# A change to a kernel

A Trainium2 kernel in raw Bass. Each change is traced through the code before it is run; then its result is given, and at the end why.

## The inputs

The reference program's inputs, by name, type and shape:

~~~text
x: float32 [3327, 256]
adj: float32 [3327, 3327]
L0_gnn_W: float32 [512, 256]
L0_gnn_a_w: float32 [256]
L0_gnn_a_b: float32 []
L0_gnn_fc_w: float32 [256, 256]
L0_gnn_fc_b: float32 [256]
L0_ffn_router_w: float32 [64, 256]
L0_ffn_w1: float32 [1024, 256]
L0_ffn_b1: float32 [1024]
L0_ffn_w2: float32 [256, 1024]
L0_ffn_b2: float32 [256]
L1_gnn_W_neigh: float32 [256, 256]
L1_gnn_b_neigh: float32 [256]
L1_gnn_W_self: float32 [256, 256]
L1_gnn_b_self: float32 [256]
L1_ffn_Wg: float32 [256, 8]
L1_ffn_bg: float32 [8]
L1_ffn_W1: float32 [8, 256, 1024]
L1_ffn_b1: float32 [8, 1024]
L1_ffn_W2: float32 [8, 512, 256]
L1_ffn_b2: float32 [8, 256]
~~~

## The kernel

This version passes the check below. Parts that the changes do not touch are left out, as marked.

~~~python
from contextlib import ExitStack
import concourse.bass as bass
from concourse import mybir
ALU = mybir.AluOpType
ACT = mybir.ActivationFunctionType
AX_X = mybir.AxisListType.X
F32 = mybir.dt.float32
F16 = mybir.dt.float16
BF16 = mybir.dt.bfloat16
I32 = mybir.dt.int32
ds = bass.ds
P = 128
N = 3327
T = -(-N // P)
NP = T * P
D = 256
KD = D // P
EPS = 1e-5
ALPHA = 0.2
FAR = float(2 ** 53)
# ... lines 21 to 26 stand in the diff
        eng.wait_ge(sem, value)
def steps(eng, body, first, last, total, unroll=2):
# ... lines 29 to 40 left out
def semaphores(nc, ctx):
    made = []
    def make(name):
        made.append(nc.alloc_semaphore(name))
        return made[-1]
    def give_back():
        nc.clear_and_free_semaphores(made)
        nc.all_engine_barrier()
    ctx.callback(give_back)
    return make
def settled(eng, passed, *waits):
    for sem, count in waits:
# ... lines 53 to 56 left out
        sb = lambda n: ctx.enter_context(nc.sbuf_tensor(f"{name}_{n}", [P, T], F32))
        self.nc, self.stats = nc, stats
        self.sum, self.mean, self.gap, self.gap2, self.m2, self.var_in, self.var, self.std, self.rstd = (
            sb(n) for n in ("sum", "mean", "gap", "gap2", "m2", "var_in", "var", "std", "rstd"))
# ... lines 61 to 66 left out
        step = Chain(dve, self.chain)
# ... lines 68 to 71 left out
        step.count = 3
# ... lines 73 to 76 left out
        step.count = 6
# ... lines 78 to 82 left out
    def normalise(self, h, rows, t):
        return self.nc.vector.tensor_scalar(h, rows, self.mean[:, ds(t, 1)], self.rstd[:, ds(t, 1)],
                                            ALU.subtract, ALU.mult)
class Chain:
    def __init__(self, eng, sem):
        self.eng, self.sem, self.count = eng, sem, 0
# ... lines 89 to 94 left out
        sb = lambda n, s, d=F32: ctx.enter_context(nc.sbuf_tensor(n, s, d))
        sem = semaphores(nc, ctx)
        X, H, S1, S2row, ident = t["X"], t["H"], t["S1"], t["S2row"], t["ident"]
# ... lines 98 to 115 left out
        block = ctx.enter_context(nc.Block())
        xv = dram["x"].rearrange("(t p) d -> p t d", p=P)
        @block.sync
        def _(sp):
            for n, (a, b) in enumerate(XG):
                sp.dma_start(X[:, a:b, :], xv[:, a:b, :]).then_inc(x_in[n], 16)
            sp.dma_start(awb[:, :, :], dram["awb"]).then_inc(w_in, 16)
            sp.dma_start(ab[:, :], dram["ab"]).then_inc(w_in, 16)
            sp.dma_start(ident[:, :], dram["ident"]).then_inc(w_in, 16)
            for u in range(2):
                sp.dma_start(t["adjf"][u][:, :], dram["adj"][u * P:(u + 1) * P, :]).then_inc(t["adj_in0"][u], 16)
            for n in range(len(XG)):
                sp.wait_ge(x_in[n], 16)
            sp.wait_ge(w_in, 64)
        @block.tensor
        def _(pe):
            pe.wait_ge(w_in, 64)
            for k in range(KD):
                mm = nc.tensor.matmul(psU[:, :], awb[:, k, :], WT[:, k, :], start=(k == 0), stop=(k == KD - 1))
            mm.then_inc(u_done, 1)
            pe.wait_ge(ones_set, 1)
            def row(t, u):
                pe.wait_ge(diag_done, t + 1)
                wait(pe, row_copied, t - 1)
                nc.tensor.matmul(psR[:, u, 0:P], ones[:, :], diag[:, t, :], start=True, stop=True).then_inc(row_done, 1)
            steps(pe, row, 2, T, T)
# ... lines 142 to 197 left out
def graph_attention(nc, t, dram):
    with ExitStack() as ctx:
        sb = lambda n, s, d=F32: ctx.enter_context(nc.sbuf_tensor(n, s, d))
        sem = semaphores(nc, ctx)
        X, H, S1, S2row, ident, stats = t["X"], t["H"], t["S1"], t["S2row"], t["ident"], t["stats"]
# ... lines 203 to 222 left out
        ps = lambda n, s: ctx.enter_context(nc.psum_tensor(n, s, F32))
        psT = [ps(f"psT{u}", [P, 8 * P]) for u in range(2)]
# ... lines 225 to 231 stand in the diff
        mask_ready, masked_ready, small, shift_ready = sem("b_mask"), sem("b_masked"), sem("b_small"), sem("b_shift")
        straight_ready, sloped_ready = sem("b_straight"), sem("b_sloped")
# ... lines 234 to 236 left out
        agg_turned, aggT_ready, fc_ready, biased, x_ready = (sem("b_aggt"), sem("b_aggT"), sem("b_fc"),
                                                             sem("b_biased"), sem("b_x"))
        block = ctx.enter_context(nc.Block())
        adjv = dram["adj"].rearrange("(t p) j -> t p j", p=P)
        slots = dram["slot_rows"].rearrange("(t s p) d -> t p s d", p=P, s=E1)
        FIRST, LAST, TOTAL = 4, T - 4, T + 3
        def live(t):
            return not isinstance(t, int) or 0 <= t < T
        @block.sync
        def _(sp):
            sp.dma_start(fcw[:, :, :], dram["fcw"].rearrange("(k p) n -> p k n", p=P)).then_inc(w_in, 16)
            sp.dma_start(fcb[:, :], dram["fcb"]).then_inc(w_in, 16)
            def load(t, u):
                if live(t):
# ... lines 251 to 261 stand in the diff
        @block.gpsimd
        def _(pool):
            pool.wait_ge(w_in, 32)
            with pool.Fori(0, T) as i:
                nc.gpsimd.tensor_tensor(X[:, i, :], X[:, i, :], fcb[:, :], ALU.add).then_inc(biased, 1)
        @block.scalar
        def _(act):
            def hi(t, u, g):
# ... lines 270 to 273 left out
                nc.scalar.activation(PThi[u][:, a * P:b * P], psT[g % 2][:, 0:(b - a) * P], ACT.Copy,
                                     scale=P_SCALE).then_inc(hi_ready, 1)
# ... lines 276 to 289 left out
            def iteration(t, u):
# ... lines 291 to 297 left out
                if live(t):
                    hi(t, u, 2)
                    hi(t, u, 3)
                if live(t - 2):
                    act.wait_ge(agg_turned, t - 1)
                    wait(act, fc_ready, t - 3)
# ... lines 304 to 310 stand in the diff
            sloped_exp(0, 0)
            no_edge(2, 0)
            steps(act, iteration, FIRST, LAST, TOTAL)
        @block.vector
# ... lines 315 to 320 stand in the diff
                settled(dve, mask_waits, (mask_ready, t + 1), (probs_ready, t - 1))
                nc.vector.tensor_tensor_reduce(score[u][:, 0:N], S2row[:, 0:N], bias[u][:, 0:N], 1.0, -2 * FAR,
                                               ALU.subtract, ALU.max, rowmax[u][:, :]).then_inc(masked_ready, 1)
            def shift(t, u):
                dve.wait_ge(masked_ready, t + 1)
                nc.vector.tensor_tensor(shifted[u][:, :], rowmax[u][:, :], S1[:, ds(t, 1)],
                                        ALU.add).then_inc(small, 1)
# ... lines 328 to 404 left out
        def _(pe):
# ... lines 406 to 428 left out
            def iteration(t, u):
# ... lines 430 to 447 left out
                if live(t - 2):
                    pe.wait_ge(aggT_ready, t - 1)
                    wait(pe, x_ready, t - 2)
                    for k in range(KD):
                        mm = nc.tensor.matmul(psF[:, 0:D], aggT[u][:, k, :], fcw[:, k, :], start=(k == 0),
                                              stop=(k == KD - 1))
                    mm.then_inc(fc_ready, 1)
# ... lines 455 to 461 stand in the diff
        make = semaphores(nc, ctx)
        sem = lambda n: make(f"{name}_{n}")
        X, ident = t["X"], t["ident"]
# ... lines 465 to 467 left out
        W = ctx.enter_context(nc.sbuf_tensor(name + "_W", [P, KD, width], F32))
        hT = [ctx.enter_context(nc.sbuf_tensor(f"{name}_hT{u}", [P, KD, P], F32)) for u in range(2)]
# ... lines 470 to 473 left out
        hi_ready, lo_ready, bias_ready = sem("hi"), sem("lo"), sem("bias")
        if bias is not None:
            bias_sb = ctx.enter_context(nc.sbuf_tensor(name + "_bias", [P, 2, width], F32))
        block = ctx.enter_context(nc.Block())
        loads = 1 + len(bias or ())
        @block.sync
        def _(sp):
            sp.dma_start(W[:, :, :], w_dram.rearrange("(k p) n -> p k n", p=P)).then_inc(w_in, 16)
            if bias is not None:
                for n, b in enumerate(bias):
                    sp.dma_start(bias_sb[:, n, :], b).then_inc(w_in, 16)
            if after is not None:
                after(sp)
            sp.wait_ge(w_in, 16 * loads)
        @block.scalar
        def _(act):
            def tile_pair(i):
                for u in range(2):
                    if H is not None:
                        act.wait_ge(h_done, i + u + 1)
                        nc.scalar.activation(H[:, i + u, 0:D], h[u][:, :], ACT.Copy,
                                             scale=H_SCALE).then_inc(hi_ready, 1)
                    act.wait_ge(turned, i + u + 1)
                    wait(act, projected, i + u - 1)
                    nc.scalar.copy(hT[u][:, :, :].rearrange("p k n -> p (k n)"), psT[u][:, 0:D]).then_inc(hT_ready, 1)
                    if HT is not None:
                        nc.scalar.copy(HT[:, :, ds((i + u) * P, P)],
                                       psT[u][:, 0:D].rearrange("p (k n) -> p k n", k=KD)).then_inc(copied, 1)
            norm.deviation(act)
            pairs(act, tile_pair)
        @block.tensor
        def _(pe):
            def turn(t, u):
                pe.wait_ge(h_done, t + 1)
                wait(pe, copied if HT is not None else hT_ready, t - 1)
                for k in range(KD):
                    mm = nc.tensor.transpose(psT[u][:, k * P:(k + 1) * P], h[u][:, k * P:(k + 1) * P], ident[:, :])
                mm.then_inc(turned, 1)
            def iteration(t, u):
                if not isinstance(t, int) or t + 1 < T:
                    turn(t + 1, 1 - u)
                pe.wait_ge(hT_ready, t + 1)
                wait(pe, out_ready, t - 1)
                for k in range(KD):
                    mm = nc.tensor.matmul(psO[u][:, 0:width], hT[u][:, k, :], W[:, k, :], start=(k == 0),
                                          stop=(k == KD - 1))
                mm.then_inc(projected, 1)
            turn(0, 0)
            pe.wait_ge(w_in, 16 * loads)
            steps(pe, iteration, 2, T - 4, T, unroll=4)
        @block.vector
        def _(dve):
            def normalise(t, u):
                wait(dve, turned, t - 1)
                if H is not None:
                    wait(dve, lo_ready, t - 1)
                norm.normalise(h[u][:, :], X[:, t, :], t).then_inc(h_done, 1)
# ... lines 531 to 559 left out
        sb = lambda n, s, d=F32: ctx.enter_context(nc.sbuf_tensor(f"{name}_{n}", s, d))
# ... lines 561 to 565 left out
        self.best = [sb(f"best{k}", [P, T]) for k in range(2)]
        self.one_hot = [sb(f"one_hot{k}", [P, T, E]) for k in range(2)]
# ... lines 568 to 585 left out
MF = F0 // P
CH = 256
# ... lines 588 to 593 stand in the diff
SLOT_TILES = E1 * T
W_PEAK = float(2 ** 14)
assert NS * P >= 2 * NP
assert NP % CH == 0 and T * E0 % RC == 0 and T * E0 // RC <= 512
def capacity_ffn(nc, t, dram):
    with ExitStack() as ctx:
        sb = lambda n, s, d=F32: ctx.enter_context(nc.sbuf_tensor(n, s, d))
        sem = semaphores(nc, ctx)
        X, HT, L = t["X"], t["HT"], t["L0"]
        w1, w1_in = t["w1"], t["w1_in"]
        w2 = sb("w2", [P, MF, D])
        b1 = t["b1"]
        b2 = sb("b2", [P, D])
# ... lines 607 to 610 left out
        before = sb("before", [P, T, E0])
# ... lines 612 to 614 left out
        z, rz, e2, gate, held = (sb(n, [P, T]) for n in ("z", "rz", "e2", "gate", "held"))
        share = [sb(f"share{k}", [P, T]) for k in range(2)]
        ps = lambda n, s: ctx.enter_context(nc.psum_tensor(n, s, F32))
        psH = [ps(f"psH{u}", [P, 512]) for u in range(2)]
        psY = [ps(f"psY{u}", [P, 512]) for u in range(2)]
# ... lines 620 to 625 left out
        biased, x_ready = sem("c_biased"), sem("c_x")
# ... lines 627 to 636 left out
        block = ctx.enter_context(nc.Block())
# ... lines 638 to 661 left out
        def _(pool):
            def share_peak(e, u):
                settled(pool, peak_waits, (peak_ready, e + 1))
                pool.dma_start(dram["peaks"][ds(e, 1), :].rearrange("e p -> p e"), peak[u][:, :]).then_inc(peak_out, 16)
                settled(pool, peak_waits, (peak_out, 16 * (e + 1)))
                pool.dma_start(peaks[u][:, :], dram["peaks"][ds(e, 1), :].to_broadcast([P, P])).then_inc(peak_in[u], 16)
            steps(pool, share_peak, 2, E1, E1)
# ... lines 669 to 763 left out
                v.tensor_scalar(t["w_unscale"][:, ds(e, 1)], guarded[:, :], 1.0 / (W_PEAK * H_SCALE), None,
                                ALU.mult).then_inc(scaled, 1)
# ... lines 766 to 825 left out
def tile_pairs(eng, body, first, last, total):
    for t in range(0, first, 2):
        body(t)
    with eng.Fori(first, last - 1, 2) as t:
# ... lines 830 to 836 stand in the diff
        X, H, own, ident = t["X"], t["H"], t["own"], t["ident"]
        stats_done = sem("d_stats")
        adjf = t["adjTf"]
        adjh = [sb(f"adjTh{u}", [P, NP], F16) for u in range(2)]
        Wn = sb("Wn", [P, KD, D])
        degree = [sb(f"degree{u}", [P, 1]) for u in range(2)]
        rdegree = [sb(f"rdegree{u}", [P, 1]) for u in range(2)]
# ... lines 844 to 858 stand in the diff
        rank = sb("rank", [P, 2])
        placed = sb("placed", [P, 2, 2, E1])
        chosen = sb("chosen1", [P, 2, E1], F16)
        tri, ones = sb("tri1", [P, P], F16), t["ones"]
        slot_i = sb("slot_i", [P, 2, 2], I32)
        ps = lambda n: ctx.enter_context(nc.psum_tensor(n, [P, 512], F32))
        acc = [ps(f"sum{u}") for u in range(2)]
        psA = [ps(f"psM{u}") for u in range(2)]
# ... lines 867 to 871 left out
        turned, aggT_ready, proj_ready, out_ready, x_ready = (sem("d_turned"), sem("d_aggT"), sem("d_proj"),
                                                              sem("d_out"), sem("d_x"))
        moment_waits, moments_ready, std_ready, rstd_ready = (sem("d_moment_waits"), sem("d_moments"), sem("d_std"),
# ... lines 875 to 885 stand in the diff
        @block.sync
        def _(sp):
# ... lines 888 to 892 left out
            def load_pair(i, with_weights):
# ... lines 894 to 897 left out
                if with_weights:
                    flat = t["W1"][:, :, :, :, :].rearrange("p e k h n -> p (e k h n)")
                    part = KD * 2 * 2 * F1
# ... lines 901 to 911 stand in the diff
        def _(act):
            def half(t, u):
                act.wait_ge(adj_in[u], 8 * (t - u) + 16)
                wait(act, acc_ready, t - 1)
                nc.scalar.copy(adjh[u][:, :], adjf[u][:, :]).then_inc(half_ready, 1)
            def mean_back(t, u):
                act.wait_ge(turned, t + 1)
                wait(act, proj_ready, t - 1)
                nc.scalar.copy(aggT[u][:, :, :].rearrange("p k n -> p (k n)"), psA[u][:, 0:D]).then_inc(aggT_ready, 1)
# ... lines 921 to 1010 left out
        def _(dve):
# ... lines 1012 to 1030 left out
            def normalise(to, t):
                return v.tensor_scalar(to, X[:, t, :], mean[:, ds(t, 1)], rstd[:, ds(t, 1)], ALU.subtract,
                                       ALU.mult)
# ... lines 1034 to 1052 left out
                def step(instruction):
                    done[0] += 1
                    instruction.then_inc(chain, 1)
                    dve.wait_ge(chain, at + done[0])
# ... lines 1057 to 1080 left out
            def write_slots(i):
                dve.wait_ge(counted, i + 2)
                v.tensor_tensor(place[:, :, :].rearrange("p u e -> p (u e)"), psR[:, 2 * E1:4 * E1],
                                region[:, :, :].rearrange("p u e -> p (u e)"), ALU.add).then_inc(placed_ready, 1)
                v.tensor_tensor(running[:, :], running[:, :], chosen[:, 0, :], ALU.add).then_inc(placed_ready, 1)
                dve.wait_ge(placed_ready, 3 * i + 2)
                v.tensor_tensor(running[:, :], running[:, :], chosen[:, 1, :], ALU.add).then_inc(counts_taken, 2)
                for k in range(2):
                    v.tensor_tensor(placed[:, k, :, :], place[:, :, :], one_hot[:, k, ds(i, 2), :],
                                    ALU.mult).then_inc(placed_ready, 1)
                dve.wait_ge(placed_ready, 3 * i + 4)
                for k in range(2):
                    v.tensor_reduce(slot_f[:, k, ds(i, 2)], placed[:, k, :, :], AX_X, ALU.add).then_inc(placed_ready, 1)
# ... lines 1094 to 1103 stand in the diff
                if isinstance(i, int) and i == 0:
                    dve.wait_ge(w_in, 16 * 8)
# ... lines 1106 to 1117 left out
        @block.gpsimd
        def _(pool):
            def body(i):
# ... lines 1121 to 1158 stand in the diff
        psX, psA = ps("ePsX", 512), ps("ePsA", 512)
        psY = [ps(f"ePsY{u}", 512) for u in range(2)]
        b_in, b2_in = sem("f_b"), sem("f_b2")
        x_in = [sem(f"f_x{u}") for u in range(2)]
        stored = [sem(f"f_stored{u}") for u in range(2)]
        lo_ready, place_kept, place_ready = sem("f_lo"), sem("f_kept"), sem("f_place")
        x_turned, hi_ready, h_ready, hb_ready, silu_ready, act_ready = (sem("f_xt"), sem("f_xT"), sem("f_h"), sem("f_hb"),
# ... lines 1166 to 1172 stand in the diff
        def live(s):
            return not isinstance(s, int) or 0 <= s < NS
        def tile_expert(eng, s):
            return eng.value_load(expert[0:1, ds(s, 1)], min_val=0, max_val=E1 - 1)
        @block.sync
        def _(sp):
            for to, name in ((limits, "limits"), (tile_no, "tile_no"), (tile_f, "tile_f")):
                sp.dma_start(to[...], dram[name]).then_inc(c_in, 16)
            sp.dma_start(b1[:, :, :], dram["eb1"]).then_inc(b_in, 16)
            sp.wait_ge(tables_ready, 2)
            def load(s, u):
                row_tile = sp.value_load(source[0:1, ds(s, 1)], min_val=0, max_val=SLOT_TILES - 1)
                wait(sp, x_turned, s - 1)
                wait(sp, place_kept, s - 1)
                sp.dma_start(xs[u][:, :], src[ds(row_tile, 1), :, :].rearrange("s p d -> p (s d)")
                             ).then_inc(x_in[u], 16)
            steps(sp, load, 2, NS - 1, NS)
            sp.wait_ge(c_in, 48)
        @block.gpsimd
        def _(pool):
            def store(s, u):
# ... lines 1194 to 1202 stand in the diff
        @block.tensor
        def _(pe):
            def turn_rows(s, u):
                pe.wait_ge(x_in[u], 8 * (s - u) + 16)
                wait(pe, lo_ready, s)
                for k in range(KD):
                    mm = nc.tensor.transpose(psX[:, k * P:(k + 1) * P], xs[u][:, k * P:(k + 1) * P], ident[:, :])
                mm.then_inc(x_turned, 1)
            def iteration(s, u):
                if live(s):
# ... lines 1213 to 1216 left out
                    for n in range(2):
                        for m, (left, k, part) in enumerate(terms):
                            mm = nc.tensor.matmul(psH[u][:, n * F1:(n + 1) * F1], left[u][:, k, :],
# ... lines 1220 to 1224 left out
                if live(s - 1):
                    pe.wait_ge(act_ready, s)
                    wait(pe, actT_ready, s - 1)
                    for k in range(KF):
                        mm = nc.tensor.transpose(psA[:, k * P:(k + 1) * P], act_sb[1 - u][:, k * P:(k + 1) * P],
                                                 ident[:, :])
                    mm.then_inc(a_turned, 1)
# ... lines 1232 to 1246 stand in the diff
        @block.scalar
        def _(act):
            def rows_back(s, u):
                act.wait_ge(x_turned, s + 1)
                wait(act, h_ready, s - 1)
                nc.scalar.activation(xT_hi[u][:, :, :].rearrange("p k n -> p (k n)"), psX[:, 0:D], ACT.Copy,
                                     scale=H_SCALE).then_inc(hi_ready, 1)
            def iteration(s, u):
# ... lines 1255 to 1283 stand in the diff
                                       ALU.subtract).then_inc(lo_ready, 1)
            def iteration(s, u):
                if live(s):
# ... lines 1287 to 1289 left out
                    v.scalar_tensor_tensor(hb[u][:, :], psH[u][:, :], t["w_unscale"][:, ds(e, 1)], b1[:, e, :], ALU.mult,
                                           ALU.add).then_inc(hb_ready, 1)
                if live(s + 1):
                    rows_lo(s + 1, 1 - u)
                if live(s):
# ... lines 1295 to 1312 stand in the diff
            step(v.tensor_tensor(over[:, :, :], wide(totals[:, :], [P, E1, T]), limits[:, :, :], ALU.is_gt))
            step(v.tensor_reduce(tiles[:, :], over[:, :, :], AX_X, ALU.add))
# ... lines 1315 to 1326 left out
            step(v.tensor_tensor(passed[:, :, :], passed[:, :, :],
                                 move[:, :].unsqueeze(1).to_broadcast([P, NS, E1]), ALU.mult))
            step(v.tensor_reduce(shift[:, :], passed[:, :, :], AX_X, ALU.add))
            step(v.tensor_tensor(shift[:, :], shift[:, :], tile_f[:, :], ALU.add))
# ... lines 1331 to 1375 stand in the diff
        t = {"X": sb("X", [P, T, D]), "ident": sb("ident", [P, P]), "stats": sb("stats", [P, T, 6])}
        t["adj_in0"] = [ctx.enter_context(nc.semaphore(f"adj_in{u}")) for u in range(2)]
        with ExitStack() as att:
            t["H"] = att.enter_context(nc.sbuf_tensor("H", [P, T, 2 * D], F16))
# ... lines 1380 to 1385 left out
        t["w_unscale"] = sb("w_unscale", [P, E1])
        t["w1_in"] = ctx.enter_context(nc.semaphore("w1_in"))
        with ExitStack() as ffn:
            t["HT"] = ffn.enter_context(nc.sbuf_tensor("HT", [P, KD, NP], F32))
            t["L0"] = ffn.enter_context(nc.sbuf_tensor("L0", [P, T, E0], F32))
            t["w1"] = ffn.enter_context(nc.sbuf_tensor("w1", [P, KD, F0], F32))
            t["b1"] = ffn.enter_context(nc.sbuf_tensor("b1", [P, MF], F32))
            def first_weights(sp):
                sp.dma_start(t["w1"][:, :, :], dram["w1T"].rearrange("(k p) n -> p k n", p=P)).then_inc(t["w1_in"], 16)
# ... lines 1395 to 1404 stand in the diff
        t["adj_in"] = [ctx.enter_context(nc.semaphore(f"adjT_in{u}")) for u in range(2)]
        with ExitStack() as experts:
            t["W1"] = experts.enter_context(nc.sbuf_tensor("W1", [P, E1, KD, 2, 2 * F1], F16))
            with ExitStack() as agg:
                t["H"] = agg.enter_context(nc.sbuf_tensor("H2", [P, T, 2 * D + 2], F16))
                t["own"] = agg.enter_context(nc.sbuf_tensor("own", [P, T, D], F32))
                t["adjTf"] = [agg.enter_context(nc.sbuf_tensor(f"adjTf{u}", [P, NP], F32)) for u in range(2)]
                def first_tiles(sp):
                    for u in range(2):
# ... lines 1414 to 1422 stand in the diff
    from concourse.bass_utils import run_bass_kernel_spmd
    a = {k: np.asarray(v) for k, v in inputs.items()}
    full = lambda v, shape: np.ascontiguousarray(np.broadcast_to(v, shape))
# ... lines 1426 to 1428 left out
    arrays = {
# ... lines 1430 to 1448 left out
        "Wg": a["L1_ffn_Wg"],
# ... lines 1450 to 1457 stand in the diff
        "eW1": np.ascontiguousarray(a["L1_ffn_W1"].reshape(E1, KD, P, 2 * F1).transpose(2, 0, 1, 3)
                                    ).reshape(P, E1, KD * 2 * F1),
        "eW2": np.ascontiguousarray(a["L1_ffn_W2"].reshape(E1, KF, P, D).transpose(2, 0, 1, 3)),
# ... lines 1461 to 1464 left out
    }
# ... lines 1466 to 1476 stand in the diff
~~~

## The check

Each version is built for the chip and then run in the instruction-level simulator with its race detector on. The run must end, and the outputs must be finite and agree with the reference within bounds. A version can fail by a data race, a semaphore race, a deadlock, NaN or inf, wrong values, a read of memory that it has not written, or a refusal by the build. The simulator fills memory that was never written with NaN and refuses most reads of bytes that still belong to an earlier tile.

## Change 1, to the kernel above

~~~diff
--- before.py
+++ after.py
@@ -21,6 +21,9 @@
 EDGE_SCALE = float(2 ** 126)
 H_SCALE = float(2 ** 11)
 P_SCALE = float(2 ** 15)
+FULL = float(2 ** 15)
+TINY = 1e-18
+ROW_BOUND = float(D ** 0.5)
 assert T % 2 == 0 and NP - N < P
 def wait(eng, sem, value):
     if not (isinstance(value, int) and value <= 0):
@@ -225,7 +228,7 @@
         acc = [ps(f"acc{u}", [P, 2 * D]) for u in range(2)]
         psA = ps("psA", [P, 512])
         psF = ps("psF", [P, 512])
-        blank = sb("blank", [P, D + 1])
+        blank = sb("blank", [P, ROW])
         zeroed, spare_in = sem("b_zeroed"), sem("b_spare")
         adj_in = t["adj_in0"]
         w_in, pad_set, mask_waits = sem("b_w"), sem("b_pad"), sem("b_mask_waits")
@@ -251,11 +254,11 @@
                     if not isinstance(t, int) or t > 1:
                         sp.wait_ge(mask_ready, t - 1)
                         sp.dma_start(adjf[u][:, :], adjv[t, :, :]).then_inc(adj_in[u], 16)
-                    sp.dma_start(slots[t, :, :, :], blank[:, :].unsqueeze(1).to_broadcast([P, E1, D + 1])
+                    sp.dma_start(slots[t, :, :, :], blank[:, :].unsqueeze(1).to_broadcast([P, E1, ROW])
                                  ).then_inc(zeroed, 16)
             sp.dma_start(blank[:, D:D + 1], dram["spare"]).then_inc(spare_in, 16)
             sp.wait_ge(spare_in, 16)
-            sp.wait_ge(pad_set, 4)
+            sp.wait_ge(pad_set, 5)
             steps(sp, load, FIRST, LAST, T)
             sp.wait_ge(w_in, 32)
             sp.wait_ge(zeroed, 16 * T)
@@ -304,7 +307,7 @@
                     nc.scalar.copy(aggT[u][:, :, :].rearrange("p k n -> p (k n)"), psA[:, 0:D]).then_inc(aggT_ready, 1)
                 if live(t + 3):
                     no_edge(t + 3, 1 - u)
-            act.wait_ge(pad_set, 4)
+            act.wait_ge(pad_set, 5)
             no_edge(0, 0)
             no_edge(1, 1)
             straight_exp(0, 0)
@@ -315,6 +318,7 @@
         def _(dve):
             nc.vector.memset(big[:, :], FAR).then_inc(pad_set, 1)
             nc.vector.memset(blank[:, 0:D], 0.0).then_inc(pad_set, 1)
+            nc.vector.memset(blank[:, D + 1:ROW], 0.0).then_inc(pad_set, 1)
             for u in range(2):
                 nc.vector.memset(probs[u][:, N:NP], 0.0).then_inc(pad_set, 1)
             def masked(t, u):
@@ -455,7 +459,7 @@
                 if live(t - 1):
                     products(t - 1, 1 - u, 3)
             pe.wait_ge(w_in, 32)
-            pe.wait_ge(pad_set, 4)
+            pe.wait_ge(pad_set, 5)
             steps(pe, iteration, FIRST, LAST, TOTAL)
 def normalised_projection(nc, t, name, w_dram, width, out, bias=None, HT=None, H=None, after=None):
     with ExitStack() as ctx:
@@ -588,6 +592,7 @@
 NCH = NP // CH
 RC = 4
 E1 = 8
+ROW = D + 2
 F1 = 512
 KF = F1 // P
 NS = (2 * NP - E1) // P + E1
@@ -830,7 +835,7 @@
         body(t)
     for t in range(last, total, 2):
         body(t)
-def mean_aggregation(nc, t, dram):
+def mean_aggregation(nc, t, dram, dest):
     with ExitStack() as ctx:
         sb = lambda n, s, d=F32: ctx.enter_context(nc.sbuf_tensor(n, s, d))
         sem = semaphores(nc, ctx)
@@ -844,15 +849,16 @@
         agg = [sb(f"mean{u}", [P, D]) for u in range(2)]
         aggT = [sb(f"meanT{u}", [P, KD, P]) for u in range(2)]
         out = [sb(f"summed{u}", [P, D]) for u in range(2)]
-        one_hot, best, slot_f, running = t["one_hot"], t["best"], t["slot_f"], t["running"]
+        running = t["running"]
+        one_hot, best, slot_f = sb("one_hot", [P, 2, T, E1]), sb("best", [P, 2, T]), sb("slot_f", [P, 2, T])
         row_stats = [sb(f"row_stats{u}", [P, 6]) for u in range(2)]
         moments = sb("moments", [P, 2, 2])
         eps, std = sb("eps", [P, 1]), sb("std", [P, 2])
         mean, rstd = sb("mean_all", [P, T]), sb("rstd_all", [P, T])
         h = [sb(f"h_r{u}", [P, D]) for u in range(2)]
         hT = sb("hT_r", [P, 2, KD, P])
-        rows = [sb(f"rows{u}", [P, 2, D + 1]) for u in range(2)]
-        places = sb("places", [P, T, 2])
+        rows = sb("rows", [P, 2, 2, ROW])
+        places = sb("places", [P, T])
         Wg, bg = sb("Wg", [P, KD, E1]), sb("bg", [P, 2, E1])
         descending, region = sb("descending", [P, 2, E1]), sb("region", [P, 2, E1])
         logits, score, rest, place = (sb(n, [P, 2, E1]) for n in ("logits", "score", "rest", "place"))
@@ -875,11 +881,12 @@
                                                               sem("d_rstd"))
         h_ready, h_turned, hT_ready, logits_done = sem("d_h"), sem("d_h_turned"), sem("d_hT"), sem("d_logits")
         logits_taken, chain, chosen_ready, counted = (sem("d_taken"), sem("d_chain"), sem("d_chosen"), sem("d_counted"))
-        placed_ready = sem("d_placed")
+        placed_ready, X_out = sem("d_placed"), sem("d_X_out")
         counts_taken, rows_ready, scatter_waits, scattered = (sem("d_counts_taken"), sem("d_rows"),
                                                               sem("d_scatter_waits"), sem("d_scattered"))
         block = ctx.enter_context(nc.Block())
         adjv = dram["adjT"]
+        acc_rows = dest.rearrange("(t p) d -> t p d", p=P)
         FIRST, LAST, TOTAL = 6, T, T + 6
         def live(t):
             return not isinstance(t, int) or 0 <= t < T
@@ -901,11 +908,19 @@
                     sp.dma_start(flat[:, ds(i * (part // 2), part)],
                                  dram["w1_parts"].rearrange("p e n -> p (e n)")[:, ds(i * (part // 2), part)]
                                  ).then_inc(W1_in, 16)
+            def store_pair(i):
+                for u in range(2):
+                    sp.wait_ge(x_ready, i + u + 1)
+                    sp.dma_start(acc_rows[i + u, :, :], X[:, i + u, :]).then_inc(X_out, 16)
             load_pair(0, True)
             with sp.Fori(2, 2 * E1 - 1, 2) as i:
                 load_pair(i, True)
+                store_pair(i - 2)
             with sp.Fori(2 * E1, T - 1, 2) as i:
                 load_pair(i, False)
+                store_pair(i - 2)
+            store_pair(T - 2)
+            sp.wait_ge(X_out, 16 * T)
             sp.wait_ge(w_in, 16 * 8)
             sp.wait_ge(W1_in, 16 * E1)
         @block.scalar
@@ -1094,10 +1109,13 @@
                 wait(dve, scattered, 32 * i)
                 for u in range(2):
                     for k in range(2):
-                        normalise(rows[u][:, k, 0:D], i + u).then_inc(rows_ready, 1)
-                    v.tensor_copy(rows[u][:, :, D], places[:, i + u, :]).then_inc(rows_ready, 1)
+                        normalise(rows[:, u, k, 0:D], i + u).then_inc(rows_ready, 1)
+                v.tensor_copy(rows[:, :, :, D], places[:, ds(i, 2)].unsqueeze(2).to_broadcast([P, 2, 2])).then_inc(rows_ready, 1)
+                for k in range(2):
+                    v.tensor_tensor(rows[:, :, k, D + 1], best[:, k, ds(i, 2)], best[:, 1 - k, ds(i, 2)],
+                                    ALU.subtract).then_inc(rows_ready, 1)
                 dve.wait_ge(placed_ready, 3 * i + 6)
-                v.tensor_copy(slot_i[:, :, :], slot_f[:, :, ds(i, 2)]).then_inc(rows_ready, 2)
+                v.tensor_scalar(slot_i[:, :, :], slot_f[:, :, ds(i, 2)], 1.0, None, ALU.mult).then_inc(rows_ready, 1)
             def body(i):
                 if live(i):
                     aggregate(i, 0)
@@ -1121,38 +1139,47 @@
                 settled(pool, scatter_waits, (rows_ready, 4 * i + 8))
                 for k in range(2):
                     for u in range(2):
-                        pool.indirect_dma_start(out=dram["slot_rows"], in_=rows[u][:, k, :], in_offset=None,
+                        pool.indirect_dma_start(out=dram["slot_rows"], in_=rows[:, u, k, :], in_offset=None,
                                                 out_offset=bass.IndirectOffsetOnAxis(ap=slot_i[:, k, u:u + 1], axis=0)
                                                 ).then_inc(scattered, 16)
             body(0)
             with pool.Fori(2, T - 1, 2) as i:
                 body(i)
             pool.wait_ge(scattered, 16 * 2 * T)
-def expert_ffn(nc, t, dram):
+def expert_ffn(nc, t, dram, out):
     with ExitStack() as ctx:
         sb = lambda n, s, d=F32: ctx.enter_context(nc.sbuf_tensor(n, s, d))
         sem = semaphores(nc, ctx)
         W1, ident, ones = t["W1"], t["ident"], t["ones"]
-        W2 = sb("W2", [P, E1, KF, D])
-        best, share = t["best"], t["share"]
+        W2p = [sb(n, [P, E1, KF, D], F16) for n in ("W2_hi", "W2_lo")]
+        W2x = sb("W2x", [P, 2, KF, D])
+        held = t["X"][:, :, :].rearrange("p t d -> p (t d)")
+        W2f = [held[:, e * KF * D:(e + 1) * KF * D].rearrange("p (k d) -> p k d", k=KF) for e in range(E1 - 2)]
+        W2f += [W2x[:, e, :, :] for e in range(2)]
+        unit = sb("e_unit", [P, P])
+        squares, b1_sq, norms, floor2, rfloor2, w2_scale = (sb("e_" + n, [P, E1]) for n in (
+            "squares", "b1_sq", "norms", "floor2", "rfloor2", "w2_scale"))
+        b1_norm, bound, bound2, rbound2, act_scale, y_back = (sb("e_" + n, [P, E1]) for n in (
+            "b1_norm", "bound", "bound2", "rbound2", "act_scale", "y_back"))
         expert, source = sb("expert", [P, NS], I32), sb("source", [P, NS], I32)
         limits, over = sb("limits", [P, E1, T]), sb("over", [P, E1, T])
         tile_no, passed = sb("tile_no", [P, NS, E1]), sb("passed", [P, NS, E1])
         tile_f, expert_f, shift = (sb(n, [P, NS]) for n in ("tile_f", "expert_f", "shift"))
         totals, tiles, move = (sb(n, [P, E1]) for n in ("totals", "tiles", "move"))
         ends = [sb(f"ends{k}", [P, E1]) for k in range(2)]
-        kept = sb("kept", [P, NS])
+        kept = sb("kept", [P, NS, 2])
+        balance, weight = sb("balance", [P, NS]), sb("weight", [P, NS])
         place = [sb(f"place{u}", [P, 1], I32) for u in range(2)]
-        gap, grown, denominator = sb("gap", [P, T]), sb("odds", [P, T]), sb("denominator", [P, T])
         b1 = sb("eb1", [P, E1, 2 * F1])
         b2 = sb("eb2", [P, E1, D])
-        xs = [sb(f"xs{u}", [P, D + 1]) for u in range(2)]
+        xs = [sb(f"xs{u}", [P, ROW]) for u in range(2)]
         xT_hi = [sb(f"xT_hi{u}", [P, KD, P], F16) for u in range(2)]
         xT_lo = [sb(f"xT_lo{u}", [P, KD, P], F16) for u in range(2)]
         hb = [sb(f"hb{u}", [P, 2 * F1]) for u in range(2)]
         silu = [sb(f"silu{u}", [P, F1]) for u in range(2)]
         act_sb = [sb(f"act{u}", [P, F1]) for u in range(2)]
-        actT = [sb(f"actT{u}", [P, KF, P]) for u in range(2)]
+        actT = [[sb(f"actT_{n}{u}", [P, KF, P], F16) for n in ("hi", "lo")] for u in range(2)]
+        yb = sb("yb", [P, D])
         ys = [sb(f"ys{u}", [P, D]) for u in range(2)]
         ps = lambda n, w: ctx.enter_context(nc.psum_tensor(n, [P, w], F32))
         psH = [ps(f"ePsH{u}", 2 * F1) for u in range(2)]
@@ -1166,7 +1193,12 @@
                                                                         sem("f_silu"), sem("f_act"))
         a_turned, actT_ready, y_ready, ys_ready = sem("f_at"), sem("f_aT"), sem("f_y"), sem("f_ys")
         c_in, chain, total_ready, tables_ready = sem("f_in"), sem("f_chain"), sem("f_total"), sem("f_tables")
-        gap_ready, grown_ready, W2_in, store_waits = (sem("f_gap"), sem("f_grown"), sem("f_W2"), sem("f_store_waits"))
+        W2_in, store_waits = [sem(f"f_W2{e}") for e in range(E1)], sem("f_store_waits")
+        unit_set, squared, summed, rooted, chain2 = (sem("f_unit"), sem("f_squared"), sem("f_summed"), sem("f_rooted"),
+                                                     sem("f_chain2"))
+        W2_hi, W2_lo, b1_squared, b1_rooted, chain3 = (sem("f_W2hi"), sem("f_W2lo"), sem("f_b1sq"), sem("f_b1root"),
+                                                       sem("f_chain3"))
+        actT_hi, balanced, weighed, yb_ready = sem("f_aThi"), sem("f_balanced"), sem("f_weighed"), sem("f_yb")
         block = ctx.enter_context(nc.Block())
         src = dram["slot_rows"].rearrange("(s p) d -> s p d", p=P)
         FIRST, LAST, TOTAL = 4, NS - 3 + (NS - 1) % 2, NS + 3
@@ -1194,9 +1226,9 @@
                 settled(pool, store_waits, (ys_ready, s + 1), (place_ready, s + 1))
                 if not isinstance(s, int) or s > 0:
                     settled(pool, store_waits, (stored[1 - u], 8 * (s + u)))
-                pool.indirect_dma_start(out=dram["results"], in_=ys[u][:, :], in_offset=None,
-                                        out_offset=bass.IndirectOffsetOnAxis(ap=place[u][:, 0:1], axis=0)
-                                        ).then_inc(stored[u], 16)
+                pool.indirect_dma_start(out=out, in_=ys[u][:, :], in_offset=None,
+                                        out_offset=bass.IndirectOffsetOnAxis(ap=place[u][:, 0:1], axis=0),
+                                        compute_op=ALU.add).then_inc(stored[u], 16)
             steps(pool, store, 2, NS - 1, NS)
             for u in range(2):
                 pool.wait_ge(stored[u], 16 * ((NS + 1 - u) // 2))
@@ -1232,15 +1264,19 @@
                 if live(s - 2):
                     e = tile_expert(pe, s - 2)
                     if isinstance(s, int) and s == 2:
-                        pe.wait_ge(W2_in, 16)
+                        pe.wait_ge(W2_lo, E1)
                     pe.wait_ge(actT_ready, s - 1)
-                    wait(pe, ys_ready, s - 3)
-                    for k in range(KF):
-                        mm = nc.tensor.matmul(psY[u][:, 0:D], actT[u][:, k, :], W2[:, e, k, :], start=(k == 0),
-                                              stop=(k == KF - 1))
+                    wait(pe, yb_ready, s - 3)
+                    for n, (left, right) in enumerate(((0, 0), (0, 1), (1, 0))):
+                        for k in range(KF):
+                            mm = nc.tensor.matmul(psY[u][:, 0:D], actT[u][left][:, k, :], W2p[right][:, e, k, :],
+                                                  start=(n == 0 and k == 0), stop=(n == 2 and k == KF - 1))
                     mm.then_inc(y_ready, 1)
             nc.tensor.matmul(psY[0][:, 0:E1], ones[:, :], t["running"][:, :], start=True,
                              stop=True).then_inc(total_ready, 1)
+            pe.wait_ge(unit_set, 1)
+            pe.wait_ge(squared, E1)
+            nc.tensor.matmul(psY[1][:, 0:E1], unit[:, :], squares[:, :], start=True, stop=True).then_inc(summed, 1)
             pe.wait_ge(tables_ready, 2)
             turn_rows(0, 0)
             steps(pe, iteration, FIRST, LAST, TOTAL)
@@ -1255,29 +1291,45 @@
                 if live(s + 1):
                     rows_back(s + 1, 1 - u)
                 if live(s - 1):
+                    e = tile_expert(act, s - 1)
                     act.wait_ge(a_turned, s)
                     wait(act, y_ready, s - 3)
-                    nc.scalar.copy(actT[1 - u][:, :, :].rearrange("p k n -> p (k n)"), psA[:, :]).then_inc(actT_ready, 1)
+                    nc.scalar.activation(actT[1 - u][0][:, :, :].rearrange("p k n -> p (k n)"), psA[:, :], ACT.Copy,
+                                         scale=act_scale[:, ds(e, 1)]).then_inc(actT_hi, 1)
                 if live(s):
                     act.wait_ge(hb_ready, s + 1)
                     wait(act, act_ready, s - 1)
                     nc.scalar.activation(silu[u][:, :], hb[u][:, 0:F1], ACT.Silu).then_inc(silu_ready, 1)
-            act.wait_ge(c_in, 48)
+                    nc.scalar.activation(balance[:, ds(s, 1)], kept[:, ds(s, 1), 1], ACT.Tanh,
+                                         scale=0.5).then_inc(balanced, 1)
+            for e in range(E1):
+                act.dma_start(W2f[e][:, :, :], dram["eW2"][:, e, :, :]).then_inc(W2_in[e], 16)
+            act.dma_start(b2[:, :, :], dram["eb2"]).then_inc(b2_in, 16)
+            for e in range(E1):
+                act.wait_ge(W2_in[e], 16)
+                nc.scalar.activation(W2p[1][:, e, :, :], W2f[e][:, :, :], ACT.Square,
+                                     accum_out=squares[:, e:e + 1]).then_inc(squared, 1)
             act.wait_ge(b_in, 16)
-            act.dma_start(W2[:, :, :, :], dram["eW2"]).then_inc(W2_in, 16)
-            act.dma_start(b2[:, :, :], dram["eb2"]).then_inc(b2_in, 16)
-            act.wait_ge(gap_ready, 1)
-            nc.scalar.activation(grown[:, :], gap[:, :], ACT.Exp).then_inc(grown_ready, 1)
+            for e in range(E1):
+                nc.scalar.activation(W2p[0][:, e, :, :].rearrange("p k d -> p (k d)"), b1[:, e, :], ACT.Square,
+                                     accum_out=b1_sq[:, e:e + 1]).then_inc(b1_squared, 1)
+            act.wait_ge(summed, 1)
+            nc.scalar.activation(norms[:, :], psY[1][:, 0:E1], ACT.Sqrt).then_inc(rooted, 1)
+            act.wait_ge(b1_squared, E1)
+            nc.scalar.activation(b1_norm[:, :], b1_sq[:, :], ACT.Sqrt).then_inc(b1_rooted, 1)
+            act.wait_ge(chain2, 3)
+            for e in range(E1):
+                nc.scalar.activation(W2p[0][:, e, :, :], W2f[e][:, :, :], ACT.Copy,
+                                     scale=w2_scale[:, e:e + 1]).then_inc(W2_hi, 1)
             rows_back(0, 0)
             steps(act, iteration, FIRST, LAST, TOTAL)
-            act.wait_ge(W2_in, 16)
             act.wait_ge(b2_in, 16)
         @block.vector
         def _(dve):
             v = nc.vector
             def rows_lo(s, u):
                 dve.wait_ge(hi_ready, s + 1)
-                v.tensor_copy(kept[:, ds(s, 1)], xs[u][:, D:D + 1]).then_inc(place_kept, 1)
+                v.tensor_scalar(kept[:, ds(s, 1), :], xs[u][:, D:ROW].unsqueeze(1), 1.0, None, ALU.mult).then_inc(place_kept, 1)
                 wait(dve, h_ready, s - 1)
                 v.scalar_tensor_tensor(xT_lo[u][:, :, :].rearrange("p k n -> p (k n)"), psX[:, 0:D], H_SCALE,
                                        xT_hi[u][:, :, :].rearrange("p k n -> p (k n)"), ALU.mult,
@@ -1295,18 +1347,33 @@
                     dve.wait_ge(silu_ready, s + 1)
                     wait(dve, a_turned, s - 1)
                     v.tensor_tensor(act_sb[u][:, :], silu[u][:, :], hb[u][:, F1:2 * F1], ALU.mult).then_inc(act_ready, 1)
+                if live(s - 1):
+                    e = tile_expert(dve, s - 1)
+                    dve.wait_ge(actT_hi, s)
+                    v.scalar_tensor_tensor(actT[1 - u][1][:, :, :].rearrange("p k n -> p (k n)"), psA[:, :],
+                                           act_scale[:, ds(e, 1)], actT[1 - u][0][:, :, :].rearrange("p k n -> p (k n)"),
+                                           ALU.mult, ALU.subtract).then_inc(actT_ready, 1)
                 if live(s - 2):
                     e = tile_expert(dve, s - 2)
+                    dve.wait_ge(balanced, s - 1)
+                    v.tensor_scalar(weight[:, ds(s - 2, 1)], balance[:, ds(s - 2, 1)], 0.5, 0.5, ALU.mult,
+                                    ALU.add).then_inc(weighed, 1)
                     dve.wait_ge(y_ready, s - 1)
                     if isinstance(s, int) and s == 2:
                         dve.wait_ge(b2_in, 16)
                     if live(s - 4):
                         dve.wait_ge(stored[u], 8 * (s - 4 - u) + 16)
                     dve.wait_ge(place_kept, s - 1)
-                    v.tensor_copy(place[u][:, :], kept[:, ds(s - 2, 1)]).then_inc(place_ready, 1)
-                    v.tensor_tensor(ys[u][:, :], psY[u][:, 0:D], b2[:, e, :], ALU.add).then_inc(ys_ready, 1)
+                    v.tensor_scalar(place[u][:, :], kept[:, ds(s - 2, 1), 0], 1.0, None, ALU.mult).then_inc(place_ready, 1)
+                    wait(dve, ys_ready, s - 2)
+                    v.scalar_tensor_tensor(yb[:, :], psY[u][:, 0:D], y_back[:, ds(e, 1)], b2[:, e, :], ALU.mult,
+                                           ALU.add).then_inc(yb_ready, 1)
+                    dve.wait_ge(yb_ready, s - 1)
+                    dve.wait_ge(weighed, s - 1)
+                    v.tensor_scalar(ys[u][:, :], yb[:, :], weight[:, ds(s - 2, 1)], None,
+                                    ALU.mult).then_inc(ys_ready, 1)
             step = Chain(dve, chain)
-            v.tensor_tensor(gap[:, :], best[:, 1, :], best[:, 0, :], ALU.subtract).then_inc(gap_ready, 1)
+            v.memset(unit[:, :], 1.0).then_inc(unit_set, 1)
             dve.wait_ge(c_in, 48)
             dve.wait_ge(total_ready, 1)
             step(v.tensor_copy(totals[:, :], psY[0][:, 0:E1]))
@@ -1331,45 +1398,34 @@
             step(v.tensor_scalar(shift[:, :], shift[:, :], float(SLOT_TILES - 1), None, ALU.min))
             v.tensor_copy(source[:, :], shift[:, :]).then_inc(tables_ready, 1)
             dve.wait_ge(tables_ready, 2)
+            dve.wait_ge(rooted, 1)
+            v.tensor_scalar(floor2[:, :], norms[:, :], TINY, None, ALU.max).then_inc(chain2, 1)
+            dve.wait_ge(chain2, 1)
+            v.reciprocal(rfloor2[:, :], floor2[:, :]).then_inc(chain2, 1)
+            dve.wait_ge(chain2, 2)
+            v.tensor_scalar(w2_scale[:, :], rfloor2[:, :], FULL, None, ALU.mult).then_inc(chain2, 1)
+            dve.wait_ge(chain2, 3)
+            dve.wait_ge(b1_rooted, 1)
+            v.scalar_tensor_tensor(bound[:, :], t["w_unscale"][:, :], W_PEAK * H_SCALE * ROW_BOUND * ROW_BOUND,
+                                   b1_norm[:, :], ALU.mult, ALU.add).then_inc(chain3, 1)
+            dve.wait_ge(chain3, 1)
+            v.tensor_tensor(bound2[:, :], bound[:, :], bound[:, :], ALU.mult).then_inc(chain3, 1)
+            dve.wait_ge(chain3, 2)
+            v.tensor_scalar(bound2[:, :], bound2[:, :], TINY, None, ALU.max).then_inc(chain3, 1)
+            dve.wait_ge(chain3, 3)
+            v.reciprocal(rbound2[:, :], bound2[:, :]).then_inc(chain3, 1)
+            v.scalar_tensor_tensor(y_back[:, :], floor2[:, :], 1.0 / (FULL * FULL), bound2[:, :], ALU.mult,
+                                   ALU.mult).then_inc(chain3, 1)
+            dve.wait_ge(chain3, 5)
+            v.tensor_scalar(act_scale[:, :], rbound2[:, :], FULL, None, ALU.mult).then_inc(chain3, 1)
+            for e in range(E1):
+                dve.wait_ge(W2_hi, e + 1)
+                v.scalar_tensor_tensor(W2p[1][:, e, :, :], W2f[e][:, :, :], w2_scale[:, e:e + 1], W2p[0][:, e, :, :],
+                                       ALU.mult, ALU.subtract).then_inc(W2_lo, 1)
+            dve.wait_ge(chain3, 6)
             rows_lo(0, 0)
             dve.wait_ge(b_in, 16)
             steps(dve, iteration, FIRST, LAST, TOTAL)
-            dve.wait_ge(grown_ready, 1)
-            step(v.tensor_scalar(denominator[:, :], grown[:, :], 1.0, None, ALU.add))
-            step(v.reciprocal(share[0][:, :], denominator[:, :]))
-            step(v.tensor_tensor(share[1][:, :], grown[:, :], share[0][:, :], ALU.mult))
-def combine_and_store(nc, t, dram, out):
-    with ExitStack() as ctx:
-        sem = semaphores(nc, ctx)
-        X, share = t["X"], t["share"]
-        results = ctx.enter_context(nc.sbuf_tensor("results", [P, T, 2, D], F32))
-        groups = [(n, min(n + 4, T)) for n in range(0, T, 4)]
-        fetched = [sem(f"g_fetched{n}") for n in range(len(groups))]
-        added, done, stored = sem("g_added"), sem("g_done"), sem("g_stored")
-        block = ctx.enter_context(nc.Block())
-        @block.scalar
-        def _(act):
-            src = dram["results"][0:2 * NP, :].rearrange("(k t p) d -> k p t d", k=2, p=P)
-            for n, (a, b) in enumerate(groups):
-                for k in range(2):
-                    act.dma_start(results[:, a:b, k, :], src[k, :, a:b, :]).then_inc(fetched[n], 16)
-        @block.vector
-        def _(dve):
-            for n in range(T):
-                if n % 4 == 0:
-                    dve.wait_ge(fetched[n // 4], 32)
-                for k in range(2):
-                    nc.vector.scalar_tensor_tensor(X[:, n, :], results[:, n, k, :], share[k][:, n:n + 1], X[:, n, :],
-                                                   ALU.mult, ALU.add).then_inc(added if k == 0 else done, 1)
-                    if k == 0:
-                        dve.wait_ge(added, n + 1)
-        @block.sync
-        def _(sp):
-            for n in range(T):
-                sp.wait_ge(done, n + 1)
-                rows = min(P, N - n * P)
-                sp.dma_start(out[n * P:n * P + rows, :], X[0:rows, n, :]).then_inc(stored, 16)
-            sp.wait_ge(stored, 16 * T)
 def gnn_program(nc, dram, out):
     with ExitStack() as ctx:
         sb = lambda n, s, d=F32: ctx.enter_context(nc.sbuf_tensor(n, s, d))
@@ -1395,10 +1451,6 @@
                 sp.dma_start(t["b1"][:, :], dram["b1c"]).then_inc(t["w1_in"], 16)
             normalised_projection(nc, t, "r0p", dram["rwT"], E0, t["L0"], HT=t["HT"], after=first_weights)
             capacity_ffn(nc, t, dram)
-        t["share"] = [sb(f"part{k}", [P, T]) for k in range(2)]
-        t["one_hot"] = sb("one_hot", [P, 2, T, E1])
-        t["best"] = sb("best", [P, 2, T])
-        t["slot_f"] = sb("slot_f", [P, 2, T])
         t["running"] = sb("running", [P, E1], F16)
         t["ones"] = sb("ones1", [P, P], F16)
         t["W1_in"] = ctx.enter_context(nc.semaphore("W1_in"))
@@ -1414,9 +1466,8 @@
                         sp.dma_start(t["adjTf"][u][:, :], dram["adjT"][u, :, :]).then_inc(t["adj_in"][u], 16)
                 normalised_projection(nc, t, "self", dram["WsT"], D, t["own"], bias=(dram["b_self"], dram["b_neigh"]),
                                       H=t["H"], after=first_tiles)
-                mean_aggregation(nc, t, dram)
-            expert_ffn(nc, t, dram)
-        combine_and_store(nc, t, dram, out)
+                mean_aggregation(nc, t, dram, out)
+            expert_ffn(nc, t, dram, out)
 def kernel(**inputs):
     import numpy as np
     import concourse.bacc as bacc
@@ -1450,8 +1501,8 @@
         "bg": full(a["L1_ffn_bg"], (P, 2, E1)),
         "desc1": full(np.arange(E1, 0, -1, dtype=np.float32), (P, 2, E1)),
         "region": full(NP * np.arange(E1, dtype=np.float32), (P, 2, E1)),
-        "spare": np.arange(2 * NP, 2 * NP + P, dtype=np.float32).reshape(P, 1),
-        "places": np.ascontiguousarray(np.arange(2 * NP, dtype=np.float32).reshape(2, T, P).transpose(2, 1, 0)),
+        "spare": np.arange(NP, NP + P, dtype=np.float32).reshape(P, 1),
+        "places": np.ascontiguousarray(np.arange(NP, dtype=np.float32).reshape(T, P).T),
         "tile_f": full(np.arange(NS, dtype=np.float32), (P, NS)),
         "limits": full(P * np.arange(T, dtype=np.float32), (P, E1, T)),
         "tile_no": full(np.arange(NS, dtype=np.float32)[:, None], (P, NS, E1)),
@@ -1466,11 +1517,10 @@
     nc = bacc.Bacc("TRN2", target_bir_lowering=False, num_devices=1)
     dram = {k: nc.dram_tensor(k + "_dram", v.shape, mybir.dt.from_np(v.dtype), kind="ExternalInput").ap()
             for k, v in arrays.items()}
-    dram["slot_rows"] = nc.dram_tensor("slot_rows", (SLOT_TILES * P, D + 1), F32, kind="Internal").ap()
-    dram["results"] = nc.dram_tensor("results_dram", (2 * NP + P, D), F32, kind="Internal").ap()
+    dram["slot_rows"] = nc.dram_tensor("slot_rows", (SLOT_TILES * P, ROW), F32, kind="Internal").ap()
     dram["w1_parts"] = nc.dram_tensor("w1_parts", (P, E1, KD * 2 * 2 * F1), F16, kind="Internal").ap()
     dram["peaks"] = nc.dram_tensor("peaks", (E1, P), F32, kind="Internal").ap()
-    out = nc.dram_tensor("out_dram", (N, D), F32, kind="ExternalOutput").ap()
+    out = nc.dram_tensor("out_dram", (NP + P, D), F32, kind="ExternalOutput").ap()
     gnn_program(nc, dram, out)
     r = run_bass_kernel_spmd(nc, [{k + "_dram": v for k, v in arrays.items()}], core_ids=[0])
-    return r.results[0]["out_dram"]
+    return r.results[0]["out_dram"][:N]
~~~

### Trace

1. The hunks, in order.
 - Constants FULL, TINY and ROW_BOUND are added, and ROW = D + 2 = 258.
 - Attention: `blank` becomes 258 wide, with a third memset feeding `pad_set`; three waits go from 4 to 5.
 - `mean_aggregation` takes `dest`, owns `one_hot`, `best` and `slot_f`, merges `rows`, shrinks `places`, adds `X_out` and `store_pair`, and rewrites the row build.
 - `expert_ffn` uses fp16 `W2p`, stages W2 in `X` and `W2x`, adds norms, bounds, `actT` hi/lo, `yb` and `weight`, and scatters with `compute_op=ALU.add` into `out`.
 - `combine_and_store` goes. Host arrays and DRAM shapes follow, with `out` now NP + P rows.

2. `pad_set`. Increments are big, `blank[:, 0:D]`, `blank[:, D + 1:ROW]` and two probs: 5, matching the printed waits. Column D comes from the spare DMA, waited with `spare_in` 16. Every blank byte is therefore written before `load` reads it.

3. `rows_ready`. The pool waits for 4i + 8, so 8 per pair. Now there are 4 normalise, 1 places copy, 2 score differences and 1 slot_i: 8. Pair 0 reaches 8, i = 2 reaches 16, i = 24 reaches 104. Scatter adds 4 × 16 = 64 per pair, equal to `32 * i`. Views: `rows[:, :, k, D + 1]` and `best[:, k, ds(i, 2)]` are both [128, 2].

4. `store_pair`. Could SP deadlock? It waits `x_ready` i + u - 1 for tiles i-2 and i-1 after `load_pair(i)`. The adjacency waits and the engine that increments `x_ready` are in lines left out, so the prefetch distance is unseen. The printed order keeps one loaded pair ahead of the stored pair. Stores cover pairs 0 to 22 in the loops and 24 after them; the wait is 16 × 26 = 416, every increment of `X_out`. X is then safe to overwrite in the next stage.

5. X as W2 staging. Each expert takes 4 × 256 = 1024 floats, and six take 6144 of X's 6656; the other two use `W2x`. Each load has its own semaphore. Printed expert code reads X no longer as node rows.

6. Scratch order. Square writes junk to `W2p[1]`, PE waits `squared` 8, then `summed`, ACT `rooted`, DVE: the low-part write is after the junk. b1 junk in `W2p[0]` is closed by `act.wait_ge(b1_squared, E1)`. `psY[1]` holds the sums, read by ACT before `rooted`; product writes wait `W2_lo` 8, which is later.

7. Scales. `w2_scale` is FULL over the Frobenius norm, so fp16 stays at or below 32768. `bound` multiplies the unscaled W1 peak by 256 and adds the b1 norm; the activation product is bounded by its square. `y_back` is floor2 × bound2 / FULL², the exact inverse. `chain3` reaches 5 before `act_scale` and 6 after. The sigmoid is 0.5·tanh(d/2) + 0.5 with d = best[k] - best[1-k], the two-way softmax the removed block computed.

8. Expert pipeline at s = 10, u = 0. ACT writes `actT[1][0]` for tile 9 after `a_turned` 10. Is tile 7 still read, as `y_ready` is awaited only to 7? PE issued tile 7's product in iteration 9, before iteration 10's transpose, and the Trainium skill's TensorE page says matmuls complete in program order. Closed. DVE writes the low half after `actT_hi` 10; PE's next psA write waits `actT_ready`, so both readers are done and do not collide.

9. `yb` is one buffer: tile 8 waits `ys_ready` 8, meaning tile 7's read is over. psY[0] for tile 8 waits `yb_ready` 7, covering tile 6. `weight` waits `balanced` 9. ACT reads `kept` of tile 10 after `hb_ready` 11, a later DVE instruction than that write, with PE's wait on the low rows between; the skill gives the DVE queue as strict FIFO. First trips 0 to 3 and last trips to 61 are guarded by `live`. The cross waits each point to an earlier iteration or an earlier place in it, so no cycle appears.

10. Accumulating scatter. Can two additions overlap? `settled(pool, store_waits, (stored[1 - u], 8 * (s + u)))`: s = 1 waits stored[0] ≥ 16, s = 2 waits stored[1] ≥ 16. They serialise. Within a tile, real tokens are distinct and spare rows are NP + p, distinct by partition. The DMA page warns of duplicates and overlapping accumulates; both are avoided.

11. Do surplus tiles add real data twice? NS = 59. With unused tiles the source moves past the used ones and is clamped to 207, expert 7's last tile, blank unless that expert takes over 3200 tokens. Part of the table building is left out. Blank rows only touch spare rows.

12. Spare rows 3328 to 3455 of `out`. `acc_rows[i + u]` covers rows 0 to 3327 only, so the adds read output DRAM that no line wrote. NaN there would stay in those rows, which `[:N]` cuts off; they are never read back into compute. The remaining question is whether an accumulate's own read of unset output DRAM is refused, which the printed lines do not settle.

13. Space in `expert_ffn`, in bytes per partition. X, ident, stats 27760; W1 65536; W2p and W2x 40960; limits/over 1664; tile tables 3776; b1 32768; b2 8192; xs 2064; xT 2048; hb 8192; silu, act and actT 12288; yb 1024; ys 2048; unit 512; the rest about 2980. Sum about 211.8 thousand against about 212,800 (about 208 KiB). It fits, by about 1 KiB. PSUM: 4 + 1 + 1 + 2 = 8 banks. The DVE instructions take one PSUM tensor input each.

14. Weighing. Counts, buffers and numeric scales close. The riskiest new access is the adding scatter: for token rows it is closed by `sp.wait_ge(X_out, 16 * T)` and the `stored[1 - u]` wait. The open doubts are the unwritten spare rows, then the narrow space margin. The forecast is a pass, with a read of unset output rows as the main alternative.

Verdict before the run: it passes the check (chance of passing: 64 in 100).

### Result

The version passed the check. It also gave the right result on a Trainium2 chip.

## Why change 1 passed

A near version deadlocked:

~~~text
DeadlockException: Deadlock detected!
simulate(): machine quiescent with 19 timeline(s) still parked — deadlock:
  core 0 I-5896: parked on SemWait { wait: SyncWait { sync_type: semaphore, id: 124, ant_name: Some("f_ys"), wait_mode: sem_ge_imm, wait_value: Some(1), wait_reg: None }, receive_overhead_ns: 8 }
  core 0 I-7257: parked on SemWait { wait: SyncWait { sync_type: semaphore, id: 142, ant_name: Some("f_chain2"), wait_mode: sem_ge_imm, wait_value: Some(3), wait_reg: None }, receive_overhead_ns: 8 }
[cut]
~~~

From that version to this one:

~~~diff
--- before.py
+++ after.py
@@ -1399,6 +1399,4 @@
             v.tensor_copy(source[:, :], shift[:, :]).then_inc(tables_ready, 1)
             dve.wait_ge(tables_ready, 2)
-            rows_lo(0, 0)
-            dve.wait_ge(b_in, 16)
             dve.wait_ge(rooted, 1)
             v.tensor_scalar(floor2[:, :], norms[:, :], TINY, None, ALU.max).then_inc(chain2, 1)
@@ -1426,4 +1424,6 @@
                                        ALU.mult, ALU.subtract).then_inc(W2_lo, 1)
             dve.wait_ge(chain3, 6)
+            rows_lo(0, 0)
+            dve.wait_ge(b_in, 16)
             steps(dve, iteration, FIRST, LAST, TOTAL)
 def gnn_program(nc, dram, out):
~~~

The easiest place to break was the start of `expert_ffn`. On ACT, `act.wait_ge(chain2, 3)` stands before `rows_back(0, 0)`, which gives the first `hi_ready`. On DVE, `rows_lo` begins with `dve.wait_ge(hi_ready, s + 1)`. DVE must therefore reach its three `chain2` increments before it calls `rows_lo(0, 0)`. The passing version does: `rooted`, the chain, the eight `W2_lo` writes and `dve.wait_ge(chain3, 6)` come first, then `rows_lo(0, 0)`.

The near version called it right after `dve.wait_ge(tables_ready, 2)`. DVE then waited for a `hi_ready` that ACT could give only after `chain2` reached 3, and the `chain2` writes stood behind DVE on the same queue. The message prints `f_chain2` with wait value 3. That is likely ACT's wait, since DVE's own `dve.wait_ge(chain2, 3)` follows waits for 1 and 2. `f_ys` at 1 is likely the pool's first store, starved in turn. The DVE wait itself falls in the cut part.

In the passing order no wait closes back: `rooted` needs `summed`, which PE issues before its `tables_ready` wait, and ACT's weight copies give `W2_hi` before `rows_back(0, 0)`. The rule comes from the code: an engine runs its stream in order, so a wait must not stand before the increments that its giver needs.

The trace in hindsight. Step 9 decided it with "no cycle appears", but its trips covered `iteration` only. The order of `rows_lo(0, 0)` and the `chain2` writes in the prologue, where the near version deadlocked, was never traced; step 6 followed the prologue only for the scratch buffers, through `rooted` to the low-part writes and `W2_lo`, and named neither `chain2` nor `hi_ready`. The pass was reached with that place open.

The space sum recounts to 211812 bytes against about 212,800, and `NS` to 59.

The result settles three doubts: the adds into unwritten spare rows were not refused by the simulator, the space fits, and `store_pair` does not hang. Step 4 rested on left-out lines for `x_ready`, and step 11 on left-out table lines.

To carry over. When a prologue gains a chain between two engines, list each engine's waits and increments in order from its first line to the loop, and check that no wait stands ahead of the increments its giver waits for.
